# A change to a kernel

A Trainium2 kernel in raw Bass. Each change is traced through the code before it is run; then its result is given, and at the end why.

## The inputs

From the reference program:

~~~python
kernel_name = 'mk_conv_seq_d2_conv_nchw512_r2_a267be'
~~~

The reference program's inputs, by name, type and shape:

~~~text
x: float32 [8, 256, 32, 32]
L0_conv_gamma: float32 [256]
L0_conv_beta: float32 [256]
L0_conv_w_qkv: float32 [768, 256]
L0_conv_b_qkv: float32 [768]
L0_conv_w_proj: float32 [256, 256]
L0_conv_b_proj: float32 [256]
L1_conv_gn_w: float32 [256]
L1_conv_gn_b: float32 [256]
L1_conv_qkv_w: float32 [768, 256]
L1_conv_proj_w: float32 [256, 256]
L1_conv_proj_b: float32 [256]
~~~

## The kernel

This version passes the check below. Parts that the changes do not touch are left out, as marked.

~~~python
from contextlib import ExitStack
import numpy as np
import concourse.bass as bass
from concourse import mybir
F32 = mybir.dt.float32
F32R = mybir.dt.float32r
ALU = mybir.AluOpType
ACT = mybir.ActivationFunctionType
AX = mybir.AxisListType
LAYERS, B, C, S = 2, 8, 256, 1024
HEADS, GROUPS = 8, 32
EPS = 1e-5
HD = C // HEADS
SCALE = float(HD) ** -0.5
P = 128
CT = C // P
HG = HEADS // CT
NT = S // P
HALF = 512
NH = S // HALF
BLOCKS = LAYERS * B
SLOTS = BLOCKS * CT
UNITS = NH * NT * HG
KROWS = 3 * HD
MROW = KROWS
POOLED = 7
ADDS = POOLED - 1
QUARTERS = 2 * NH
STAGE_DMAS = 2 * 3
MAX_BANKS = 3
MAX_GROUP = HG * NH
LEAD = 4
AHEAD = NT * HG + LEAD
LATER = 1
PV_AT = 3
DENSE_AT = 1
SUMS_AT = 8
ROW_AT = 6
STATS_AT = 13
GN_AT = 20
NORMALISE_AT = 25
LOOP_FROM, LOOP_SLOTS = 1, 4
LOOPS = (SLOTS - 4) // LOOP_SLOTS
class Slot:
    def __init__(self, n, j, phase):
        self.n, self.j = n, j
        self.g = phase % 2
        self.qk = phase % 2
        self.v = (phase // 2) % 2
        self.phase = phase
def plain(n):
    return Slot(n, n // 2, n % 4)
def looped(i, k):
    return Slot(LOOP_SLOTS * i + LOOP_FROM + k, 2 * i + (LOOP_FROM + k) // 2, (LOOP_FROM + k) % 4)
def run_slots(eng, slot):
    slot(plain(0), first=True)
    with eng.Fori(0, LOOPS) as i:
        for k in range(LOOP_SLOTS):
            slot(looped(i, k))
    for n in range(LOOP_FROM + LOOPS * LOOP_SLOTS, SLOTS):
        slot(plain(n), has_next=n + 1 < SLOTS, has_second=n + 2 < SLOTS)
def max_unit_at(n, u):
    w = AHEAD + u
    return (n, w) if w < UNITS else (n + 1, w - UNITS)
def max_row_at(n, u):
    e = (AHEAD + u - ROW_AT) // MAX_GROUP
    return (n, e) if e < NT else (n + 1, e - NT)
def max_bank(u):
    return u % MAX_BANKS if u < UNITS - 1 else (u + 1) % MAX_BANKS
def attention_layers(nc, x, w_qkv, w_proj, pars, bias_v, bias_proj, ident_in, group_in, out):
    nc.disable_value_cache = True
    ctx = ExitStack()
    with ctx:
        def sb(name, shape, dt=F32):
            return ctx.enter_context(nc.sbuf_tensor(name, shape, dt))
        def bank(name):
            return ctx.enter_context(nc.psum_tensor(name, [P, HALF], F32))
        def sem(name):
            return ctx.enter_context(nc.semaphore(name))
        between = nc.dram_tensor("between", [B, CT, P, S], F32).ap()
        wq = sb("wq", [P, CT, 3 * C])
# ... lines 82 to 85 left out
        ident = sb("ident", [P, P])
        group = sb("group", [P, P])
        ones = sb("ones", [P, HD])
        eps = sb("eps", [P, CT])
        neg_half = sb("neg_half", [P, CT])
        xn = sb("xn", [P, CT, S])
        stats = sb("stats", [P, CT, NH, 6])
        mv = sb("mv", [P, CT, QUARTERS, 2])
        sq4 = sb("sq4", [P, CT, QUARTERS])
        inv_count = sb("inv_count", [P, CT, QUARTERS])
# ... lines 96 to 99 left out
        gn_a = sb("gn_a", [P, CT])
        gn_c = sb("gn_c", [P, CT])
        stage = {w: sb("stage_" + w, [P, S], F32R) for w in ("qh", "ql", "kh", "kl")}
        qs = [sb(f"qs{b}", [P, HG, S], F32R) for b in range(2)]
        ks = [sb(f"ks{b}", [P, HG, S], F32R) for b in range(2)]
# ... lines 105 to 115 left out
        ps_m = [bank(f"ps_m{b}") for b in range(MAX_BANKS)]
        ps_v = bank("ps_v")
        ps_d = bank("ps_d")
        ps_a = bank("ps_a")
        loaded = sem("constants_loaded")
        weights = sem("weights_loaded")
        wproj_loaded = sem("wproj_loaded")
        x_loaded = sem("x_loaded")
        res_loaded = sem("res_loaded")
        stored = sem("stored")
        staged = [sem(f"staged_head{h}") for h in range(HG)]
        const_dve = sem("const_dve")
        bn_done = sem("bn_done")
        mv_done = sem("mv_done")
        gm_ready = sem("gm_ready")
        gm_done = sem("gm_done")
        gn_step = sem("gn_step")
        xn_done = sem("xn_done")
        qk_ready = sem("qk_ready")
        qkh_done = sem("qkh_done")
        qkl_done = sem("qkl_done")
        v_ready = sem("v_ready")
        v_done = sem("v_done")
        proj_ready = sem("proj_ready")
# ... lines 140 to 150 left out
        raw_done = sem("raw_done")
        divide_step = sem("divide_step")
        norm_done = sem("norm_done")
        block = ctx.enter_context(nc.Block())
        @block.sync
        def _(sp):
            sp.dma_start(ident[:, :], ident_in).then_inc(loaded, 16)
            sp.dma_start(group[:, :], group_in).then_inc(loaded, 16)
            def load_block(layer, src, image, parity):
                for ct in range(CT):
                    sp.dma_start(xn[:, ct, :], src[image, ct]).then_inc(x_loaded, 16)
                sp.dma_start(par[:, parity, :], pars[layer]).then_inc(x_loaded, 16)
            def load_weights(layer):
                sp.dma_start(wq[:, :, :], w_qkv[layer]).then_inc(weights, 16)
                sp.dma_start(bv[:, :], bias_v[layer]).then_inc(weights, 16)
            def load_residual(layer, src, image):
                for ct in range(CT):
                    sp.dma_start(res[:, NH * ct:NH * ct + NH, :],
                                 src[image, ct].rearrange("p (h s) -> p h s", h=NH)).then_inc(res_loaded, 16)
                sp.dma_start(bp[:, :], bias_proj[layer]).then_inc(res_loaded, 16)
            def store_block(dst, j, image):
                for piece in range(CT * NH):
                    sp.wait_ge(proj_done, CT * NH * j + piece + 1)
                    h, ct = piece // CT, piece % CT
                    sp.dma_start(dst[image, ct][:, h * HALF:(h + 1) * HALF],
                                 res[:, NH * ct + h, :]).then_inc(stored, 16)
            def stage_slot(n, b):
                sp.wait_ge(qkl_done, 4 * n + 4)
                for h in range(HG):
                    for dst, parts in ((ks[b], ("kh", "kl", "kh")), (qs[b], ("qh", "qh", "ql"))):
                        for r, part in enumerate(parts):
                            sp.dma_start(dst[HD * r:HD * (r + 1), h, :].bitcast(F32),
                                         stage[part][HD * h:HD * (h + 1), :].bitcast(F32)).then_inc(staged[h], 16)
            load_block(0, x, 0, 0)
            load_weights(0)
            sp.dma_start(wp[:, :, :], w_proj[0]).then_inc(wproj_loaded, 16)
            stage_slot(0, 0)
            stage_slot(1, 1)
            sp.wait_ge(qk_ready, 8)
            load_block(0, x, 1, 1)
            def body(i, next_layer, done_layer):
                nsrc = x if next_layer == 0 else between
                dsrc, ddst = (x, between) if done_layer == 0 else (between, out)
                for k in range(LOOP_SLOTS):
                    s = looped(i, k)
                    if s.g == 0:
                        sp.wait_ge(qk_ready, 4 * (2 * s.j + 2))
                        if isinstance(i, int) and s.j == B - 1:
                            sp.wait_ge(v_done, 4 * B)
                            load_weights(1)
                            sp.wait_ge(weights, 64)
                        load_block(next_layer, nsrc, s.j + 1 - B * next_layer, 1 - s.v)
                    sp.wait_ge(st_ready, UNITS * s.n)
                    stage_slot(s.n + 1, 1 - s.qk)
                    if s.g == 1:
                        if not (isinstance(s.j, int) and s.j == 0):
                            sp.wait_ge(stored, 16 * CT * NH * s.j)
                        load_residual(done_layer, dsrc, s.j - B * done_layer)
                        continue
                    store_block(ddst, s.j - 1, s.j - 1 - B * done_layer)
                    if isinstance(i, int) and s.j == B:
                        sp.dma_start(wp[:, :, :], w_proj[1]).then_inc(wproj_loaded, 16)
                        sp.wait_ge(wproj_loaded, 32)
            turn = B // 2 - 1
# ... lines 215 to 233 left out
        def _(pe):
# ... lines 235 to 241 left out
            def scores_t(s, u):
                hf, t, h = u // (NT * HG), u // HG % NT, u % HG
                if not (isinstance(s.n, int) and UNITS * s.n + u < 2):
                    pe.wait_ge(exp_done, UNITS * s.n + u - 1)
                if t == 0:
                    pe.wait_ge(mrow_done, NT * s.n + HG * hf + h + 1)
                pe.matmul(ps_t[u % 2][:, :], ks[s.qk][0:KROWS + 1, h, t * P:(t + 1) * P],
                          qs[s.qk][0:KROWS + 1, h, hf * HALF:(hf + 1) * HALF],
                          start=True, stop=True).then_inc(st_ready, 1)
# ... lines 251 to 263 left out
            def max_rows(n, e, sums, stats_done=None):
                pe.wait_ge(neg_done, NT * n + e + 1)
                aux_free(NT * n + e, sums, stats_done)
                for t in range(NT // NH):
                    mm = pe.matmul(ps_a[MROW:MROW + 1, t * P:(t + 1) * P], neg_max[:, e % 2, t:t + 1],
                                   ident[:, :], start=True, stop=True)
                mm.then_inc(mrow_ready, 1)
            def weighted_values(s, hf, t):
                half = NH * s.n + hf
                pe.wait_ge(exp_done, HG * (NT * half + t + 1))
                if t == 0:
                    if not (isinstance(half, int) and half == 0):
                        pe.wait_ge(raw_done, half)
                    if hf == 0:
                        pe.wait_ge(v_done, 4 * s.j + 4)
                for h in range(HG):
                    c = (s.g * HG + h) * HD
                    mm = pe.matmul(ps_v[HD * h:HD * (h + 1), :], v[s.v][:, t, c:c + HD],
                                   pt[t % 4][:, h, :], start=(t == 0), stop=(t == NT - 1))
                mm.then_inc(pv_done, 1)
            def sums(s, hf, mrows):
                half = NH * s.n + hf
                pe.wait_ge(pool_added, ADDS * half + ADDS)
                aux_free(mrows, half)
                tiles = [pt[t % 4] for t in range(POOLED, NT)] + [acc[hf]]
                for k, tile in enumerate(tiles):
                    for h in range(HG):
                        mm = pe.matmul(ps_a[HD * h:HD * (h + 1), :], ones[:, :], tile[:, h, :],
                                       start=(k == 0), stop=(k == len(tiles) - 1))
                mm.then_inc(sum_ready, 1)
            def project_qk(g, r, kt):
                which, hf = r // NH, r % NH
                c = which * C + g * P
                mm = pe.matmul(ps_d[:, :], wq[:, kt, c:c + P], xn[:, kt, hf * HALF:(hf + 1) * HALF],
                               start=(kt == 0), stop=(kt == CT - 1))
                if kt == CT - 1:
                    mm.then_inc(qk_ready, 1)
            def project_v(r, t):
                for kt in range(CT):
                    mm = pe.matmul(ps_d[:, t * C:(t + 1) * C], xn[:, kt, (2 * r + t) * P:(2 * r + t + 1) * P],
                                   wq[:, kt, 2 * C:3 * C], start=(kt == 0), stop=(kt == CT - 1))
                if t == 1:
                    mm.then_inc(v_ready, 1)
            def project_out(piece, kt):
                hf, ct = piece // CT, piece % CT
                mm = pe.matmul(ps_d[:, :], wp[:, kt, ct * P:(ct + 1) * P],
                               att[:, kt, hf * HALF:(hf + 1) * HALF], start=(kt == 0), stop=(kt == CT - 1))
                if kt == CT - 1:
                    mm.then_inc(proj_ready, 1)
            def group_stats(j, mrows, nsums):
                pe.wait_ge(mv_done, MV_STEPS * (j + 1))
                aux_free(mrows, nsums)
                for quarter in range(QUARTERS):
                    mm = pe.matmul(ps_a[:, 0:2 * CT], group[:, :], mv[:, :, quarter, :],
                                   start=(quarter == 0), stop=(quarter == QUARTERS - 1))
                mm.then_inc(gm_ready, 1)
            def dense(s, u, first, has_next, has_second):
                step = u // HG
                r, part = step // 2 % 4, step % 2
                if step < UNITS // HG // 2:
# ... lines 324 to 331 left out
                    if s.g == 1 and has_second:
                        if part == 0:
                            if r == 0:
                                pe.wait_ge(qkl_done, 4 * (s.n + 1) + 4)
                            else:
                                pe.wait_ge(v_done, 4 * (s.j + 1) + r)
                        project_v(r, part)
                elif has_second:
                    if part == 0:
                        if r:
                            pe.wait_ge(qkl_done, 4 * (s.n + 2) + r)
                        elif s.g == 1:
                            pe.wait_ge(v_done, 4 * (s.j + 1) + 4)
                        else:
                            pe.wait_ge(xn_done, CT * (s.j + 2))
                            if not first:
                                pe.wait_ge(proj_done, 4 * s.j)
                    project_qk(s.g, r, part)
                elif not has_next and step >= LAST_OUT:
                    piece, part = (step - LAST_OUT) // 2, (step - LAST_OUT) % 2
                    if part == 0:
                        pe.wait_ge(proj_done, 4 * s.j + piece)
                        pe.wait_ge(norm_done, NH * s.n + 1)
                    project_out(piece, part)
            def slot(s, first=False, has_next=True, has_second=True):
                prev = None if first else Slot(s.n - 1, s.j - (1 - s.g), (s.phase + 3) % 4)
                sums_before = NH * s.n - (not first)
                rows_before = NT * s.n + HG
                stats_done = 1 if first else None
                for u in range(UNITS):
                    scores_t(s, u)
                    if has_next or AHEAD + u < UNITS:
                        scores_for_max(s.n, s.qk, u)
                    if u % MAX_GROUP == ROW_AT and (has_next or max_row_at(0, u)[0] == 0):
                        max_rows(*max_row_at(s.n, u), sums_before, stats_done)
                        rows_before, stats_done = rows_before + 1, None
                    if u == SUMS_AT and not first:
                        sums(prev, NH - 1, rows_before)
                        sums_before = sums_before + 1
                    if u == SUMS_AT + UNITS // NH:
                        sums(s, 0, rows_before)
                        sums_before = sums_before + 1
                    if s.g == 0 and has_second and u == GN_AT:
                        group_stats(s.j + 1, rows_before, sums_before)
                        stats_done = s.j + 2
                    if u % HG == DENSE_AT:
                        dense(s, u, first, has_next, has_second)
                    if u % HG == PV_AT:
                        done = u // HG - 1
                        if done >= 0:
                            weighted_values(s, done // NT, done % NT)
                        elif not first:
                            weighted_values(prev, NH - 1, NT - 1)
            pe.wait_ge(loaded, 32)
            pe.wait_ge(const_dve, CONSTANTS)
            group_stats(0, 0, 0)
            pe.wait_ge(weights, 32)
            pe.wait_ge(wproj_loaded, 16)
            pe.wait_ge(xn_done, CT)
            for r in range(4):
                if r:
                    pe.wait_ge(qkl_done, r)
                for kt in range(CT):
                    project_qk(0, r, kt)
            for r in range(4):
                if r == 0:
                    pe.wait_ge(qkl_done, 4)
                else:
                    pe.wait_ge(v_done, r)
                for t in range(2):
                    project_v(r, t)
            for w in range(AHEAD):
                scores_for_max(-1, 1, w - AHEAD + UNITS)
                if w % MAX_GROUP == 0 and w // MAX_GROUP < 4:
                    r = w // MAX_GROUP
                    if r == 0:
                        pe.wait_ge(v_done, 4)
                    else:
                        pe.wait_ge(qkl_done, 4 + r)
                    for kt in range(CT):
                        project_qk(1, r, kt)
                if w % MAX_GROUP == 3 and w > MAX_GROUP:
                    max_rows(0, w // MAX_GROUP - 1, 0, 1)
            run_slots(pe, slot)
            last = plain(SLOTS - 1)
            weighted_values(last, NH - 1, NT - 1)
            sums(last, NH - 1, NT * SLOTS)
            for piece in range(CT, CT * NH):
                pe.wait_ge(proj_done, 4 * (BLOCKS - 1) + piece)
                if piece == CT:
                    pe.wait_ge(norm_done, NH * SLOTS)
                for kt in range(CT):
                    project_out(piece, kt)
        @block.scalar
        def _(act):
# ... lines 427 to 440 left out
            def max_row(n, b, e):
                hf, h = e // HG, e % HG
                act.wait_ge(mrow_ready, NT * n + e + 1)
                act.activation(qs[b][MROW:MROW + 1, h, hf * HALF:(hf + 1) * HALF], ps_a[MROW:MROW + 1, :],
                               ACT.Identity).then_inc(mrow_done, 1)
            def values_out(half):
                act.wait_ge(pv_done, NT * half + NT)
                if not (isinstance(half, int) and half == 0):
                    act.wait_ge(norm_done, half)
                act.activation(raw[:, :], ps_v[:, :], ACT.Identity).then_inc(raw_done, 1)
            def qk_high(n, g, parity, r):
                which, hf = r // NH, r % NH
                if r == 0 and not (isinstance(n, int) and n == 0):
                    for h in range(HG):
                        act.wait_ge(staged[h], 16 * STAGE_DMAS * n)
                act.wait_ge(qk_ready, 4 * n + r + 1)
                dst = stage["qh" if which == 0 else "kh"]
                act.activation(dst[:, hf * HALF:(hf + 1) * HALF], ps_d[:, :], ACT.Identity,
                               bias=par[:, parity, 4 + 2 * which + g:5 + 2 * which + g]).then_inc(qkh_done, 1)
            def group_stats_out(j):
                act.wait_ge(gm_ready, j + 1)
                act.activation(gm[:, :, :], ps_a[:, 0:2 * CT].rearrange("p (c k) -> p c k", c=CT),
                               ACT.Identity).then_inc(gm_done, 1)
            def normalise(j, ct):
                act.wait_ge(gn_step, GN_STEPS * (j + 1))
                act.activation(xn[:, ct, :], xn[:, ct, :], ACT.Identity, scale=gn_a[:, ct:ct + 1],
                               bias=gn_c[:, ct:ct + 1]).then_inc(xn_done, 1)
            def slot(s, first=False, has_next=True, has_second=True):
                for u in range(UNITS):
                    exp(s, u)
                    if u == PV_AT + LATER and not first:
                        values_out(NH * s.n - 1)
                    if u == PV_AT + LATER + UNITS // NH:
                        values_out(NH * s.n)
                    row = u - LATER
                    if row % MAX_GROUP == ROW_AT and (has_next or max_row_at(0, row)[0] == 0):
                        n, e = max_row_at(s.n, row)
                        max_row(n, s.qk if e >= HG else 1 - s.qk, e)
                    if s.g == 0 and has_second and u == GN_AT + LATER:
                        group_stats_out(s.j + 1)
                    if s.g == 0 and has_second and (u - NORMALISE_AT) // 2 in range(CT) and u % 2 == 1:
                        normalise(s.j + 1, (u - NORMALISE_AT) // 2)
                    if has_second and u >= UNITS // 2 and u % (2 * HG) == DENSE_AT + HG + LATER:
                        qk_high(s.n + 2, s.g, 1 - s.v, (u - UNITS // 2) // (2 * HG))
            group_stats_out(0)
            for ct in range(CT):
                normalise(0, ct)
            for r in range(4):
                qk_high(0, 0, 0, r)
            for r in range(4):
                qk_high(1, 1, 0, r)
                if r:
# ... lines 493 to 495 left out
            values_out(NH * SLOTS - 1)
        @block.vector
        def _(dve):
            dve.memset(ones[:, :], 1.0).then_inc(const_dve, 1)
            dve.memset(neg_half[:, :], -0.5).then_inc(const_dve, 1)
            dve.memset(eps[:, :], EPS).then_inc(const_dve, 1)
            dve.memset(inv_count[:, :, :], QUARTERS / S).then_inc(const_dve, 1)
            for b in range(2):
                dve.memset(ks[b][MROW:MROW + 1, :, :].bitcast(F32), 1.0).then_inc(const_dve, 1)
                dve.memset(qs[b][MROW:MROW + 1, :, :].bitcast(F32), 0.0).then_inc(const_dve, 1)
            def max_unit(slot_n, u):
                n, w = max_unit_at(slot_n, u)
                e, t, kf = w // MAX_GROUP, w // NH % (NT // NH), w % NH
                dve.wait_ge(sm_ready, UNITS * n + w + 1)
                if w % MAX_GROUP == 0 and not (isinstance(n, int) and NT * n + e < 2):
                    dve.wait_ge(neg_done, NT * n + e - 1)
                dve.tensor_reduce(raw_max[:, e % 2, t, kf:kf + 1], ps_m[max_bank(u)][:, :], AX.X, ALU.max)\
                   .then_inc(max_done, 1)
                if w % MAX_GROUP == MAX_GROUP - 1:
                    dve.wait_ge(max_done, UNITS * n + w + 1)
                    if not (isinstance(n, int) and NT * n + e < 2):
                        dve.wait_ge(mrow_ready, NT * n + e - 1)
                    dve.tensor_reduce(neg_max[:, e % 2, :], raw_max[:, e % 2, :, :], AX.X, ALU.max,
                                      negate=True).then_inc(neg_done, 1)
            def qk_low(n, g, parity, r):
                which, hf = r // NH, r % NH
                cols = slice(hf * HALF, (hf + 1) * HALF)
                hi, lo = (stage["qh"], stage["ql"]) if which == 0 else (stage["kh"], stage["kl"])
                dve.wait_ge(qkh_done, 4 * n + r + 1)
                dve.scalar_tensor_tensor(out=lo[:, cols], in0=ps_d[:, :],
                                         scalar=par[:, parity, 4 + 2 * which + g:5 + 2 * which + g],
                                         in1=hi[:, cols].bitcast(F32), op0=ALU.add,
                                         op1=ALU.subtract).then_inc(qkl_done, 1)
            def v_out(j, parity, r):
                dve.wait_ge(v_ready, 4 * j + r + 1)
                dve.tensor_tensor(v[parity][:, 2 * r:2 * r + 2, :], ps_d[:, :].rearrange("p (t c) -> p t c", t=2),
                                  bv[:, :].rearrange("p (t c) -> p t c", t=2), ALU.add).then_inc(v_done, 1)
            def channel_stats(j, part):
                ct, hf = part // NH, part % NH
                if part == 0:
                    dve.wait_ge(x_loaded, 48 * (j + 1))
                dve.bn_stats(stats[:, ct, hf, :], xn[:, ct, hf * HALF:(hf + 1) * HALF]).then_inc(bn_done, 1)
            def divide(half, g, hf, step):
                if step == 0:
                    dve.wait_ge(sum_ready, half + 1)
                    dve.transpose(turned[:, :], ps_a[:, :]).then_inc(divide_step, 1)
                elif step == 1:
                    dve.wait_ge(divide_step, 3 * half + 1)
                    dve.reciprocal(rden[:, :], turned[:, 0:HALF:HD]).then_inc(divide_step, 1)
                elif step == 2:
                    dve.wait_ge(divide_step, 3 * half + 2)
                    dve.transpose(ps_a[:, :], rden[:, :].unsqueeze(2).to_broadcast([P, HALF // HD, HD]))\
                       .then_inc(divide_step, 1)
                else:
                    dve.wait_ge(raw_done, half + 1)
                    dve.wait_ge(divide_step, 3 * half + 3)
                    dve.tensor_tensor(att[:, g, hf * HALF:(hf + 1) * HALF], raw[:, :], ps_a[:, :],
                                      ALU.mult).then_inc(norm_done, 1)
            def project_out(j, piece):
                hf, ct = piece // CT, piece % CT
                if piece == 0:
                    dve.wait_ge(res_loaded, 48 * (j + 1))
                dve.wait_ge(proj_ready, 4 * j + piece + 1)
                r = res[:, NH * ct + hf, :]
                dve.scalar_tensor_tensor(out=r, in0=ps_d[:, :], scalar=bp[:, ct:ct + 1], in1=r,
                                         op0=ALU.add, op1=ALU.add).then_inc(proj_done, 1)
            def slot(s, first=False, has_next=True, has_second=True):
                for u in range(UNITS):
                    if has_next or AHEAD + u < UNITS:
                        max_unit(s.n, u)
                    step = u - SUMS_AT - LATER
                    if step in range(DIVIDE_STEPS) and not first:
                        divide(NH * s.n - 1, 1 - s.g, NH - 1, step)
                    step -= UNITS // NH
                    if step in range(DIVIDE_STEPS):
                        if s.g == 0 and not first and step == DIVIDE_STEPS - 1:
                            dve.wait_ge(proj_ready, 4 * s.j)
                        divide(NH * s.n, s.g, 0, step)
                    if s.g == 0 and has_second and u - STATS_AT in range(CT * NH):
                        channel_stats(s.j + 1, u - STATS_AT)
                    if u % (2 * HG) == DENSE_AT + HG + LATER:
                        r = u // (2 * HG) % 4
                        if u < UNITS // 2 and s.g == 0 and not first:
                            project_out(s.j - 1, r)
                        if u < UNITS // 2 and s.g == 1 and has_second:
                            v_out(s.j + 1, 1 - s.v, r)
                        if not has_next and (u - LATER) // HG > LAST_OUT:
                            project_out(s.j, ((u - LATER) // HG - LAST_OUT) // 2)
                    if has_second and u >= UNITS // 2 and u % (2 * HG) == DENSE_AT + HG + 2 * LATER:
                        qk_low(s.n + 2, s.g, 1 - s.v, (u - UNITS // 2) // (2 * HG))
            for part in range(CT * NH):
                channel_stats(0, part)
            for r in range(4):
                qk_low(0, 0, 0, r)
            dve.wait_ge(weights, 32)
            for r in range(4):
                v_out(0, 0, r)
            for w in range(AHEAD):
                max_unit(-1, w - AHEAD + UNITS)
                if w % MAX_GROUP == 2 and w // MAX_GROUP < 4:
                    qk_low(1, 1, 0, w // MAX_GROUP)
            run_slots(dve, slot)
            for step in range(DIVIDE_STEPS):
                divide(NH * SLOTS - 1, 1, NH - 1, step)
            for piece in range(CT, CT * NH):
                project_out(BLOCKS - 1, piece)
        @block.gpsimd
        def _(pool):
            def mean_square(j):
                pool.wait_ge(bn_done, CT * NH * (j + 1))
                parts = stats[:, :, :, :].rearrange("p c h (o k) -> p c (h o) k", o=2)
                mean, m2 = parts[:, :, :, 1], parts[:, :, :, 2]
                pool.tensor_tensor(sq4[:, :, :], mean, mean, ALU.mult).then_inc(mv_done, 1)
                pool.tensor_tensor(mv[:, :, :, 1], m2, inv_count[:, :, :], ALU.mult).then_inc(mv_done, 1)
                pool.tensor_copy(mv[:, :, :, 0], mean).then_inc(mv_done, 1)
                pool.wait_ge(mv_done, MV_STEPS * j + 3)
                pool.tensor_tensor(mv[:, :, :, 1], mv[:, :, :, 1], sq4[:, :, :], ALU.add).then_inc(mv_done, 1)
            def scale_and_shift(j, parity):
                pool.wait_ge(gm_done, j + 1)
                step = [0]
                def then(ins):
                    ins.then_inc(gn_step, 1)
                    step[0] += 1
                    pool.wait_ge(gn_step, GN_STEPS * j + step[0])
                then(pool.tensor_tensor(sq[:, :], gm[:, :, 0], gm[:, :, 0], ALU.mult))
                then(pool.tensor_tensor(var[:, :], gm[:, :, 1], sq[:, :], ALU.subtract))
                then(pool.tensor_tensor(var[:, :], var[:, :], eps[:, :], ALU.add))
                then(pool.tensor_tensor(rstd[:, :], var[:, :], neg_half[:, :], ALU.pow))
                then(pool.tensor_tensor(gn_a[:, :], rstd[:, :], par[:, parity, 0:2], ALU.mult))
                then(pool.tensor_tensor(sq[:, :], gm[:, :, 0], gn_a[:, :], ALU.mult))
                then(pool.tensor_tensor(gn_c[:, :], par[:, parity, 2:4], sq[:, :], ALU.subtract))
            def add(half, hf, t):
                pool.wait_ge(exp_done, HG * (NT * half + t + 1))
                if t == 1:
                    if not (isinstance(half, int) and half < NH):
                        pool.wait_ge(sum_ready, half - 1)
                    a = pt[0]
                else:
                    pool.wait_ge(pool_added, ADDS * half + t - 1)
                    a = acc[hf]
                pool.tensor_tensor(acc[hf][:, :, :], a[:, :, :], pt[t % 4][:, :, :], ALU.add).then_inc(pool_added, 1)
            def slot(s, first=False, has_next=True, has_second=True):
                for hf in range(NH):
                    for t in range(1, POOLED):
                        add(NH * s.n + hf, hf, t)
                        if s.g == 0 and has_second and hf == 0 and t == 2:
                            mean_square(s.j + 1)
                        if s.g == 0 and has_second and hf == 0 and t == 3:
                            scale_and_shift(s.j + 1, 1 - s.v)
            pool.wait_ge(const_dve, CONSTANTS)
            mean_square(0)
            scale_and_shift(0, 0)
            run_slots(pool, slot)
MV_STEPS = 4
GN_STEPS = 7
DIVIDE_STEPS = 4
LAST_OUT = 12
CONSTANTS = 8
_OUT = (B, C, 32, 32)
def kernel(x, L0_conv_gamma, L0_conv_beta, L0_conv_w_qkv, L0_conv_b_qkv, L0_conv_w_proj, L0_conv_b_proj,
           L1_conv_gn_w, L1_conv_gn_b, L1_conv_qkv_w, L1_conv_proj_w, L1_conv_proj_b):
# ... lines 657 to 668 left out
    arrays = {
# ... lines 670 to 674 left out
        "bias_v_dram": np.stack([np.ascontiguousarray(np.broadcast_to(np.tile(bias[2], HALF // C), (P, HALF)))
# ... lines 676 to 682 left out
    args = [nc.dram_tensor(name, a.shape, F32, kind="ExternalInput").ap() for name, a in arrays.items()]
    out = nc.dram_tensor("out_dram", [B, CT, P, S], F32, kind="ExternalOutput").ap()
# ... lines 685 to 688 left out
~~~

## The check

Each version is built for the chip and then run in the instruction-level simulator with its race detector on. The run must end, and the outputs must be finite and agree with the reference within bounds. A version can fail by a data race, a semaphore race, a deadlock, NaN or inf, wrong values, a read of memory that it has not written, or a refusal by the build. The simulator fills memory that was never written with NaN and refuses most reads of bytes that still belong to an earlier tile. The race detector takes semaphore waits and drains, with what follows from them, as order. Queue order serves between TensorE's matmuls and transposes, except in the row-tile case below; on another engine it does not order a compute instruction's write after an earlier compute instruction's read, whatever the distance. It also counts as data races, when nothing orders them, two engines on one PSUM bank and 32-partition quadrant, reads included; two matmuls from different row tiles of one tiling mode into one bank and quadrant; and two Pool instructions in which different Q7 cores both read or both write the same 16 partitions, the cores being counted from each operand's start partition. A wait on an engine's compute instruction covers its earlier compute instructions. Most reads of SBUF or PSUM bytes last written under another tensor's name are refused, padding included.

## Change 1, to the kernel above

~~~diff
--- before.py
+++ after.py
@@ -34,11 +34,12 @@
 LATER = 1
 PV_AT = 3
 DENSE_AT = 1
-SUMS_AT = 8
-ROW_AT = 6
-STATS_AT = 13
-GN_AT = 20
-NORMALISE_AT = 25
+SUMS_AT = 9
+ROW_AT = 7
+DIVIDE_AT = (1, 2, 2, 3)
+STATS_AT = (17, 19, 25, 27)
+GN_AT = 36
+NORMALISE_AT = (50, 52, 54, 58)
 LOOP_FROM, LOOP_SLOTS = 1, 4
 LOOPS = (SLOTS - 4) // LOOP_SLOTS
 class Slot:
@@ -58,7 +59,7 @@
         for k in range(LOOP_SLOTS):
             slot(looped(i, k))
     for n in range(LOOP_FROM + LOOPS * LOOP_SLOTS, SLOTS):
-        slot(plain(n), has_next=n + 1 < SLOTS, has_second=n + 2 < SLOTS)
+        slot(plain(n), has_next=n + 1 < SLOTS, has_second=n + 2 < SLOTS, has_third=n + 3 < SLOTS)
 def max_unit_at(n, u):
     w = AHEAD + u
     return (n, w) if w < UNITS else (n + 1, w - UNITS)
@@ -88,7 +89,7 @@
         ones = sb("ones", [P, HD])
         eps = sb("eps", [P, CT])
         neg_half = sb("neg_half", [P, CT])
-        xn = sb("xn", [P, CT, S])
+        xn = [sb(f"xn{b}", [P, CT, S]) for b in range(2)]
         stats = sb("stats", [P, CT, NH, 6])
         mv = sb("mv", [P, CT, QUARTERS, 2])
         sq4 = sb("sq4", [P, CT, QUARTERS])
@@ -124,7 +125,8 @@
         res_loaded = sem("res_loaded")
         stored = sem("stored")
         staged = [sem(f"staged_head{h}") for h in range(HG)]
-        const_dve = sem("const_dve")
+        constants_set = sem("constants_set")
+        ones_row_set = sem("ones_row_set")
         bn_done = sem("bn_done")
         mv_done = sem("mv_done")
         gm_ready = sem("gm_ready")
@@ -151,14 +153,13 @@
         raw_done = sem("raw_done")
         divide_step = sem("divide_step")
         norm_done = sem("norm_done")
+        start_banks = [ps_d] + ps_m
         block = ctx.enter_context(nc.Block())
         @block.sync
         def _(sp):
-            sp.dma_start(ident[:, :], ident_in).then_inc(loaded, 16)
-            sp.dma_start(group[:, :], group_in).then_inc(loaded, 16)
             def load_block(layer, src, image, parity):
                 for ct in range(CT):
-                    sp.dma_start(xn[:, ct, :], src[image, ct]).then_inc(x_loaded, 16)
+                    sp.dma_start(xn[parity][:, ct, :], src[image, ct]).then_inc(x_loaded, 16)
                 sp.dma_start(par[:, parity, :], pars[layer]).then_inc(x_loaded, 16)
             def load_weights(layer):
                 sp.dma_start(wq[:, :, :], w_qkv[layer]).then_inc(weights, 16)
@@ -182,24 +183,27 @@
                             sp.dma_start(dst[HD * r:HD * (r + 1), h, :].bitcast(F32),
                                          stage[part][HD * h:HD * (h + 1), :].bitcast(F32)).then_inc(staged[h], 16)
             load_block(0, x, 0, 0)
+            sp.dma_start(group[:, :], group_in).then_inc(loaded, 16)
+            sp.dma_start(ident[:, :], ident_in).then_inc(loaded, 16)
             load_weights(0)
+            sp.wait_ge(x_loaded, 48)
+            load_block(0, x, 1, 1)
             sp.dma_start(wp[:, :, :], w_proj[0]).then_inc(wproj_loaded, 16)
             stage_slot(0, 0)
             stage_slot(1, 1)
-            sp.wait_ge(qk_ready, 8)
-            load_block(0, x, 1, 1)
             def body(i, next_layer, done_layer):
                 nsrc = x if next_layer == 0 else between
                 dsrc, ddst = (x, between) if done_layer == 0 else (between, out)
                 for k in range(LOOP_SLOTS):
                     s = looped(i, k)
-                    if s.g == 0:
-                        sp.wait_ge(qk_ready, 4 * (2 * s.j + 2))
-                        if isinstance(i, int) and s.j == B - 1:
-                            sp.wait_ge(v_done, 4 * B)
-                            load_weights(1)
-                            sp.wait_ge(weights, 64)
-                        load_block(next_layer, nsrc, s.j + 1 - B * next_layer, 1 - s.v)
+                    if isinstance(i, int) and s.n == 2 * B - 2:
+                        sp.wait_ge(qk_ready, 4 * 2 * B)
+                        sp.wait_ge(v_done, 4 * B)
+                        load_weights(1)
+                        sp.wait_ge(weights, 64)
+                    if s.g == 1:
+                        sp.wait_ge(qkl_done, 4 * (2 * s.j + 2))
+                        load_block(next_layer, nsrc, s.j + 2 - B * next_layer, s.v)
                     sp.wait_ge(st_ready, UNITS * s.n)
                     stage_slot(s.n + 1, 1 - s.qk)
                     if s.g == 1:
@@ -291,16 +295,16 @@
                         mm = pe.matmul(ps_a[HD * h:HD * (h + 1), :], ones[:, :], tile[:, h, :],
                                        start=(k == 0), stop=(k == len(tiles) - 1))
                 mm.then_inc(sum_ready, 1)
-            def project_qk(g, r, kt):
+            def project_qk(g, parity, r, kt, bank=ps_d):
                 which, hf = r // NH, r % NH
                 c = which * C + g * P
-                mm = pe.matmul(ps_d[:, :], wq[:, kt, c:c + P], xn[:, kt, hf * HALF:(hf + 1) * HALF],
+                mm = pe.matmul(bank[:, :], wq[:, kt, c:c + P], xn[parity][:, kt, hf * HALF:(hf + 1) * HALF],
                                start=(kt == 0), stop=(kt == CT - 1))
                 if kt == CT - 1:
                     mm.then_inc(qk_ready, 1)
-            def project_v(r, t):
+            def project_v(parity, r, t, bank=ps_d):
                 for kt in range(CT):
-                    mm = pe.matmul(ps_d[:, t * C:(t + 1) * C], xn[:, kt, (2 * r + t) * P:(2 * r + t + 1) * P],
+                    mm = pe.matmul(bank[:, t * C:(t + 1) * C], xn[parity][:, kt, (2 * r + t) * P:(2 * r + t + 1) * P],
                                    wq[:, kt, 2 * C:3 * C], start=(kt == 0), stop=(kt == CT - 1))
                 if t == 1:
                     mm.then_inc(v_ready, 1)
@@ -335,7 +339,7 @@
                                 pe.wait_ge(qkl_done, 4 * (s.n + 1) + 4)
                             else:
                                 pe.wait_ge(v_done, 4 * (s.j + 1) + r)
-                        project_v(r, part)
+                        project_v(1 - s.v, r, part)
                 elif has_second:
                     if part == 0:
                         if r:
@@ -343,21 +347,21 @@
                         elif s.g == 1:
                             pe.wait_ge(v_done, 4 * (s.j + 1) + 4)
                         else:
-                            pe.wait_ge(xn_done, CT * (s.j + 2))
+                            pe.wait_ge(xn_done, CT * NH * (s.j + 2))
                             if not first:
                                 pe.wait_ge(proj_done, 4 * s.j)
-                    project_qk(s.g, r, part)
+                    project_qk(s.g, 1 - s.v, r, part)
                 elif not has_next and step >= LAST_OUT:
                     piece, part = (step - LAST_OUT) // 2, (step - LAST_OUT) % 2
                     if part == 0:
                         pe.wait_ge(proj_done, 4 * s.j + piece)
                         pe.wait_ge(norm_done, NH * s.n + 1)
                     project_out(piece, part)
-            def slot(s, first=False, has_next=True, has_second=True):
+            def slot(s, first=False, has_next=True, has_second=True, has_third=True):
                 prev = None if first else Slot(s.n - 1, s.j - (1 - s.g), (s.phase + 3) % 4)
                 sums_before = NH * s.n - (not first)
                 rows_before = NT * s.n + HG
-                stats_done = 1 if first else None
+                stats_done = None
                 for u in range(UNITS):
                     scores_t(s, u)
                     if has_next or AHEAD + u < UNITS:
@@ -371,9 +375,9 @@
                     if u == SUMS_AT + UNITS // NH:
                         sums(s, 0, rows_before)
                         sums_before = sums_before + 1
-                    if s.g == 0 and has_second and u == GN_AT:
-                        group_stats(s.j + 1, rows_before, sums_before)
-                        stats_done = s.j + 2
+                    if s.g == 1 and has_third and u == GN_AT:
+                        group_stats(s.j + 2, rows_before, sums_before)
+                        stats_done = s.j + 3
                     if u % HG == DENSE_AT:
                         dense(s, u, first, has_next, has_second)
                     if u % HG == PV_AT:
@@ -383,35 +387,30 @@
                         elif not first:
                             weighted_values(prev, NH - 1, NT - 1)
             pe.wait_ge(loaded, 32)
-            pe.wait_ge(const_dve, CONSTANTS)
             group_stats(0, 0, 0)
             pe.wait_ge(weights, 32)
             pe.wait_ge(wproj_loaded, 16)
-            pe.wait_ge(xn_done, CT)
+            pe.wait_ge(xn_done, CT * NH)
             for r in range(4):
-                if r:
-                    pe.wait_ge(qkl_done, r)
                 for kt in range(CT):
-                    project_qk(0, r, kt)
+                    project_qk(0, 0, r, kt, start_banks[r])
             for r in range(4):
-                if r == 0:
-                    pe.wait_ge(qkl_done, 4)
-                else:
-                    pe.wait_ge(v_done, r)
+                pe.wait_ge(qkl_done, r + 1)
                 for t in range(2):
-                    project_v(r, t)
+                    project_v(0, r, t, start_banks[r])
+            group_stats(1, 0, 0)
+            pe.wait_ge(v_done, 4)
+            pe.wait_ge(ones_row_set, 2)
             for w in range(AHEAD):
                 scores_for_max(-1, 1, w - AHEAD + UNITS)
                 if w % MAX_GROUP == 0 and w // MAX_GROUP < 4:
                     r = w // MAX_GROUP
-                    if r == 0:
-                        pe.wait_ge(v_done, 4)
-                    else:
+                    if r:
                         pe.wait_ge(qkl_done, 4 + r)
                     for kt in range(CT):
-                        project_qk(1, r, kt)
+                        project_qk(1, 0, r, kt)
                 if w % MAX_GROUP == 3 and w > MAX_GROUP:
-                    max_rows(0, w // MAX_GROUP - 1, 0, 1)
+                    max_rows(0, w // MAX_GROUP - 1, 0, 2)
             run_slots(pe, slot)
             last = plain(SLOTS - 1)
             weighted_values(last, NH - 1, NT - 1)
@@ -448,24 +447,25 @@
                 if not (isinstance(half, int) and half == 0):
                     act.wait_ge(norm_done, half)
                 act.activation(raw[:, :], ps_v[:, :], ACT.Identity).then_inc(raw_done, 1)
-            def qk_high(n, g, parity, r):
+            def qk_high(n, g, parity, r, bank=ps_d):
                 which, hf = r // NH, r % NH
                 if r == 0 and not (isinstance(n, int) and n == 0):
                     for h in range(HG):
                         act.wait_ge(staged[h], 16 * STAGE_DMAS * n)
                 act.wait_ge(qk_ready, 4 * n + r + 1)
                 dst = stage["qh" if which == 0 else "kh"]
-                act.activation(dst[:, hf * HALF:(hf + 1) * HALF], ps_d[:, :], ACT.Identity,
+                act.activation(dst[:, hf * HALF:(hf + 1) * HALF], bank[:, :], ACT.Identity,
                                bias=par[:, parity, 4 + 2 * which + g:5 + 2 * which + g]).then_inc(qkh_done, 1)
             def group_stats_out(j):
                 act.wait_ge(gm_ready, j + 1)
                 act.activation(gm[:, :, :], ps_a[:, 0:2 * CT].rearrange("p (c k) -> p c k", c=CT),
                                ACT.Identity).then_inc(gm_done, 1)
-            def normalise(j, ct):
+            def normalise(j, parity, part):
+                ct, cols = part // NH, slice(part % NH * HALF, (part % NH + 1) * HALF)
                 act.wait_ge(gn_step, GN_STEPS * (j + 1))
-                act.activation(xn[:, ct, :], xn[:, ct, :], ACT.Identity, scale=gn_a[:, ct:ct + 1],
-                               bias=gn_c[:, ct:ct + 1]).then_inc(xn_done, 1)
-            def slot(s, first=False, has_next=True, has_second=True):
+                act.activation(xn[parity][:, ct, cols], xn[parity][:, ct, cols], ACT.Identity,
+                               scale=gn_a[:, ct:ct + 1], bias=gn_c[:, ct:ct + 1]).then_inc(xn_done, 1)
+            def slot(s, first=False, has_next=True, has_second=True, has_third=True):
                 for u in range(UNITS):
                     exp(s, u)
                     if u == PV_AT + LATER and not first:
@@ -473,20 +473,23 @@
                     if u == PV_AT + LATER + UNITS // NH:
                         values_out(NH * s.n)
                     row = u - LATER
-                    if row % MAX_GROUP == ROW_AT and (has_next or max_row_at(0, row)[0] == 0):
+                    if row % MAX_GROUP == ROW_AT and not (first and row < 0) and (has_next or max_row_at(0, row)[0] == 0):
                         n, e = max_row_at(s.n, row)
-                        max_row(n, s.qk if e >= HG else 1 - s.qk, e)
-                    if s.g == 0 and has_second and u == GN_AT + LATER:
-                        group_stats_out(s.j + 1)
-                    if s.g == 0 and has_second and (u - NORMALISE_AT) // 2 in range(CT) and u % 2 == 1:
-                        normalise(s.j + 1, (u - NORMALISE_AT) // 2)
+                        max_row(n, s.qk if max_row_at(0, row)[0] == 0 else 1 - s.qk, e)
+                    if s.g == 1 and has_third and u == GN_AT + LATER:
+                        group_stats_out(s.j + 2)
+                    if s.g == 1 and has_third and u in NORMALISE_AT:
+                        normalise(s.j + 2, s.v, NORMALISE_AT.index(u))
                     if has_second and u >= UNITS // 2 and u % (2 * HG) == DENSE_AT + HG + LATER:
                         qk_high(s.n + 2, s.g, 1 - s.v, (u - UNITS // 2) // (2 * HG))
             group_stats_out(0)
-            for ct in range(CT):
-                normalise(0, ct)
+            for part in range(CT * NH):
+                normalise(0, 0, part)
             for r in range(4):
-                qk_high(0, 0, 0, r)
+                qk_high(0, 0, 0, r, start_banks[r])
+            group_stats_out(1)
+            for part in range(CT * NH):
+                normalise(1, 1, part)
             for r in range(4):
                 qk_high(1, 1, 0, r)
                 if r:
@@ -496,13 +499,6 @@
             values_out(NH * SLOTS - 1)
         @block.vector
         def _(dve):
-            dve.memset(ones[:, :], 1.0).then_inc(const_dve, 1)
-            dve.memset(neg_half[:, :], -0.5).then_inc(const_dve, 1)
-            dve.memset(eps[:, :], EPS).then_inc(const_dve, 1)
-            dve.memset(inv_count[:, :, :], QUARTERS / S).then_inc(const_dve, 1)
-            for b in range(2):
-                dve.memset(ks[b][MROW:MROW + 1, :, :].bitcast(F32), 1.0).then_inc(const_dve, 1)
-                dve.memset(qs[b][MROW:MROW + 1, :, :].bitcast(F32), 0.0).then_inc(const_dve, 1)
             def max_unit(slot_n, u):
                 n, w = max_unit_at(slot_n, u)
                 e, t, kf = w // MAX_GROUP, w // NH % (NT // NH), w % NH
@@ -517,24 +513,24 @@
                         dve.wait_ge(mrow_ready, NT * n + e - 1)
                     dve.tensor_reduce(neg_max[:, e % 2, :], raw_max[:, e % 2, :, :], AX.X, ALU.max,
                                       negate=True).then_inc(neg_done, 1)
-            def qk_low(n, g, parity, r):
+            def qk_low(n, g, parity, r, bank=ps_d):
                 which, hf = r // NH, r % NH
                 cols = slice(hf * HALF, (hf + 1) * HALF)
                 hi, lo = (stage["qh"], stage["ql"]) if which == 0 else (stage["kh"], stage["kl"])
                 dve.wait_ge(qkh_done, 4 * n + r + 1)
-                dve.scalar_tensor_tensor(out=lo[:, cols], in0=ps_d[:, :],
+                dve.scalar_tensor_tensor(out=lo[:, cols], in0=bank[:, :],
                                          scalar=par[:, parity, 4 + 2 * which + g:5 + 2 * which + g],
                                          in1=hi[:, cols].bitcast(F32), op0=ALU.add,
                                          op1=ALU.subtract).then_inc(qkl_done, 1)
-            def v_out(j, parity, r):
+            def v_out(j, parity, r, bank=ps_d):
                 dve.wait_ge(v_ready, 4 * j + r + 1)
-                dve.tensor_tensor(v[parity][:, 2 * r:2 * r + 2, :], ps_d[:, :].rearrange("p (t c) -> p t c", t=2),
+                dve.tensor_tensor(v[parity][:, 2 * r:2 * r + 2, :], bank[:, :].rearrange("p (t c) -> p t c", t=2),
                                   bv[:, :].rearrange("p (t c) -> p t c", t=2), ALU.add).then_inc(v_done, 1)
-            def channel_stats(j, part):
+            def channel_stats(j, parity, part):
                 ct, hf = part // NH, part % NH
                 if part == 0:
                     dve.wait_ge(x_loaded, 48 * (j + 1))
-                dve.bn_stats(stats[:, ct, hf, :], xn[:, ct, hf * HALF:(hf + 1) * HALF]).then_inc(bn_done, 1)
+                dve.bn_stats(stats[:, ct, hf, :], xn[parity][:, ct, hf * HALF:(hf + 1) * HALF]).then_inc(bn_done, 1)
             def divide(half, g, hf, step):
                 if step == 0:
                     dve.wait_ge(sum_ready, half + 1)
@@ -559,20 +555,19 @@
                 r = res[:, NH * ct + hf, :]
                 dve.scalar_tensor_tensor(out=r, in0=ps_d[:, :], scalar=bp[:, ct:ct + 1], in1=r,
                                          op0=ALU.add, op1=ALU.add).then_inc(proj_done, 1)
-            def slot(s, first=False, has_next=True, has_second=True):
+            def slot(s, first=False, has_next=True, has_second=True, has_third=True):
                 for u in range(UNITS):
                     if has_next or AHEAD + u < UNITS:
                         max_unit(s.n, u)
-                    step = u - SUMS_AT - LATER
-                    if step in range(DIVIDE_STEPS) and not first:
-                        divide(NH * s.n - 1, 1 - s.g, NH - 1, step)
-                    step -= UNITS // NH
-                    if step in range(DIVIDE_STEPS):
-                        if s.g == 0 and not first and step == DIVIDE_STEPS - 1:
-                            dve.wait_ge(proj_ready, 4 * s.j)
-                        divide(NH * s.n, s.g, 0, step)
-                    if s.g == 0 and has_second and u - STATS_AT in range(CT * NH):
-                        channel_stats(s.j + 1, u - STATS_AT)
+                    for step, at in enumerate(DIVIDE_AT):
+                        if u == SUMS_AT + at and not first:
+                            divide(NH * s.n - 1, 1 - s.g, NH - 1, step)
+                        if u == SUMS_AT + UNITS // NH + at:
+                            if s.g == 0 and not first and step == len(DIVIDE_AT) - 1:
+                                dve.wait_ge(proj_ready, 4 * s.j)
+                            divide(NH * s.n, s.g, 0, step)
+                    if s.g == 1 and has_third and u in STATS_AT:
+                        channel_stats(s.j + 2, s.v, STATS_AT.index(u))
                     if u % (2 * HG) == DENSE_AT + HG + LATER:
                         r = u // (2 * HG) % 4
                         if u < UNITS // 2 and s.g == 0 and not first:
@@ -584,18 +579,20 @@
                     if has_second and u >= UNITS // 2 and u % (2 * HG) == DENSE_AT + HG + 2 * LATER:
                         qk_low(s.n + 2, s.g, 1 - s.v, (u - UNITS // 2) // (2 * HG))
             for part in range(CT * NH):
-                channel_stats(0, part)
+                channel_stats(0, 0, part)
             for r in range(4):
-                qk_low(0, 0, 0, r)
+                qk_low(0, 0, 0, r, start_banks[r])
             dve.wait_ge(weights, 32)
             for r in range(4):
-                v_out(0, 0, r)
+                v_out(0, 0, r, start_banks[r])
+            for part in range(CT * NH):
+                channel_stats(1, 1, part)
             for w in range(AHEAD):
                 max_unit(-1, w - AHEAD + UNITS)
                 if w % MAX_GROUP == 2 and w // MAX_GROUP < 4:
                     qk_low(1, 1, 0, w // MAX_GROUP)
             run_slots(dve, slot)
-            for step in range(DIVIDE_STEPS):
+            for step in range(len(DIVIDE_AT)):
                 divide(NH * SLOTS - 1, 1, NH - 1, step)
             for piece in range(CT, CT * NH):
                 project_out(BLOCKS - 1, piece)
@@ -634,23 +631,29 @@
                     pool.wait_ge(pool_added, ADDS * half + t - 1)
                     a = acc[hf]
                 pool.tensor_tensor(acc[hf][:, :, :], a[:, :, :], pt[t % 4][:, :, :], ALU.add).then_inc(pool_added, 1)
-            def slot(s, first=False, has_next=True, has_second=True):
+            def slot(s, first=False, has_next=True, has_second=True, has_third=True):
                 for hf in range(NH):
                     for t in range(1, POOLED):
                         add(NH * s.n + hf, hf, t)
-                        if s.g == 0 and has_second and hf == 0 and t == 2:
-                            mean_square(s.j + 1)
-                        if s.g == 0 and has_second and hf == 0 and t == 3:
-                            scale_and_shift(s.j + 1, 1 - s.v)
-            pool.wait_ge(const_dve, CONSTANTS)
+                        if s.g == 1 and has_third and hf == 0 and t == 4:
+                            mean_square(s.j + 2)
+                        if s.g == 1 and has_third and hf == 1 and t == 1:
+                            scale_and_shift(s.j + 2, s.v)
+            for tile, value in ((ones, 1.0), (neg_half, -0.5), (eps, EPS)):
+                pool.memset(tile[:, :], value).then_inc(constants_set, 1)
+            pool.memset(inv_count[:, :, :], QUARTERS / S).then_inc(constants_set, 1)
+            pool.wait_ge(constants_set, 4)
             mean_square(0)
             scale_and_shift(0, 0)
+            for b in range(2):
+                pool.memset(ks[b][MROW:MROW + 1, :, :].bitcast(F32), 1.0).then_inc(ones_row_set, 1)
+                pool.wait_ge(ones_row_set, b + 1)
+            mean_square(1)
+            scale_and_shift(1, 1)
             run_slots(pool, slot)
 MV_STEPS = 4
 GN_STEPS = 7
-DIVIDE_STEPS = 4
 LAST_OUT = 12
-CONSTANTS = 8
 _OUT = (B, C, 32, 32)
 def kernel(x, L0_conv_gamma, L0_conv_beta, L0_conv_w_qkv, L0_conv_b_qkv, L0_conv_w_proj, L0_conv_b_proj,
            L1_conv_gn_w, L1_conv_gn_b, L1_conv_qkv_w, L1_conv_proj_w, L1_conv_proj_b):
~~~

### Trace

1. The diff, in order.
 - Constants: SUMS_AT 9, ROW_AT 7, DIVIDE_AT, STATS_AT, GN_AT 36, NORMALISE_AT; `has_third` is added.
 - `xn` becomes two tiles. `const_dve` becomes `constants_set` and `ones_row_set`. `start_banks = [ps_d] + ps_m`.
 - SP: `load_block` writes `xn[parity]`; the prologue is reordered; `load_weights(1)` moves to a test on n = 14; block loads move to g == 1 slots with j + 2.
 - PE: projections take a parity and a bank; `xn_done` counts 4 per block; group stats move to g == 1; the prologue uses four banks and adds `group_stats(1)`.
 - ACT: `normalise` runs in four parts; `max_row` accepts row -1 except in the first slot.
 - DVE: memsets removed; `divide` and `channel_stats` re-timed.
 - Pool: now makes the constants and the ones row of `ks`; the zero row of `qs` is gone; `mean_square` and `scale_and_shift` are re-timed.

2. Sizes: UNITS = 64, MAX_GROUP = 8, AHEAD = 36, SLOTS = 32, LOOPS = 7 (slots 1 to 28 looped). The second `xn` adds 8 KiB per partition. The large tiles visible or implied (stage 16, qs 32, ks 32, xn 16, wq 6 KiB, and the value, probability and residual buffers) come to roughly 191 KiB against about 208 KiB usable. No tight sum arises.

3. ROW_AT = 7. PE issues `max_rows` at u = 7, 15, ..., 63. At u = 7, e = 36//8 = 4; at u = 63, e = 92//8 = 11, which is (n+1, 3). The prologue issues e = 0..3 at w = 11, 19, 27, 35. ACT uses row = u - 1: rows -1, 7, ..., 55. Row -1 gives e = 28//8 = 3 of slot n, matching PE's u = 63 in the slot before. In slot 0 it is skipped because the prologue owns e = 3. Buffer choice: row -1 has slot part 0, so `qs[s.qk]`; row 39 gives (n+1, 0), so `1 - s.qk`. Last slot: PE issues 7..31 and ACT rows -1..31, e = 3..7. Eight per slot on both sides.

4. Can `scores_t` hang on the later row? h = 3 at u = 3 waits for `mrow_done` NT·n+4, and ACT gives it at u = 0 after exp 0, which needs only e = 0. At u = 35, e = 7 comes from PE u = 31 and ACT u = 32. DVE's `neg_max` for that e is ready at u = 27. No cycle.

5. ps_a bookkeeping. `rows_before` starts at NT·n+4, which is right with u = 63 counted; it is NT·n+5 at `sums` (u = 9) and NT·n+8 at u = 36. `sums_before` is 2n-1 until u = 9 (2n in slot 0), then 2n until u = 41. `group_stats` at 36 passes (8n+8, 2n); the next `max_rows`, at 39, carries `stats_done = s.j + 3`, the count after block j+2. The body of `aux_free` is left out; its arguments agree with the true counts. ACT reads at 37, before any need at 39.

6. DIVIDE_AT = (1, 2, 2, 3): steps 1 and 2 share a u, but enumerate keeps their order and each retains its `divide_step` wait. `turned` is rewritten only after `sum_ready`, which PE issues after its ps_a guard.

7. Double-buffered `xn`: does the DMA of block j+2 overwrite bytes still in use? It targets parity s.v in slot 2j+1 after `qkl_done >= 4*(2*s.j+2)`, slots through 2j+1. PE reads block j for v(j), then qk(2j+1), in slot 2j-1; that low-part increment follows both on PE. DVE and ACT readers of `par[:, s.v]` are covered by the same count. Trip j = 0: `qkl_done` 8, the prologue's total. Middle, j = 6 at slot 13: block 8. Last, j = 13 at slot 27: block 15. Slot 29 has `has_third` false. All sixteen blocks load once, and `x_loaded` 48(j+3) fits.

8. Layer turn. With i = 3, the g == 1 slots load blocks 8 and 9, the same two as the old g == 0 form, so `nsrc` is still right. Image 0 of `between` at slot 13: SP waited for stored 64·5 in slot 11, so it has landed.

9. Weights: block 8 now loads before `load_weights(1)`, so `xn_done` no longer orders PE's reads of `wq` behind that DMA. Does PE at slot 14, u = 33 read old weights? SP at n = 14 waits `qk_ready` 64 and `v_done` 32 (all layer 0 readers done in slot 13), loads, waits `weights` 64, and only then runs `stage_slot(15)`. PE begins scores for slot 15 at u = 28, before u = 33, and these read DMA-written `qs`/`ks`. The wait on `staged` there is in the left-out `scores_for_max`, but `staged` has no other printed PE consumer. The order then holds through SP: the Trainium skill states that a full completion count means the data landed.

10. Prologue banks. qk r goes to bank r; v r waits `qkl_done` r+1, which follows ACT's and DVE's reads of that bank. Each v bank has two column groups with start flags; by the Trainium skill's PSUM page a later start clears bits, not data, and the first group is already complete. `v_done` 4 precedes the first ps_m score and the ps_d projection of slot 1. `group_stats(1)` rewrites ps_a after `xn_done` 4, later on ACT than `group_stats_out(0)`.

11. Prologue cycle? DVE v_out, then stats(1); Pool ones rows, then `mean_square(1)`; PE `group_stats(1)`; ACT out; Pool `scale_and_shift(1)`; ACT normalise; qk_high(1). Each link waits only on earlier ones. `max_rows(0, ..., 0, 2)` matches `gm_done` 2. Slot 0 waits `xn_done` 8, which both normalisations give.

12. Pool hazards. The `ks` row memset starts at partition 96, so its core differs from that of full-height instructions. Before it, the last `then` waits `gn_step` 7; after each memset comes `wait_ge(ones_row_set, b + 1)`. Ordered on both sides. `ones` reaches PE through `mv_done`. A float32 memset in SBUF is legal there.

13. Re-timed statistics. `stats` is rewritten by DVE at 17 after PE consumed the previous `mv_done` and fed DVE. `mv`: Pool waited `gm_done` for the previous block. `gm` and `gn_a`: ACT waited for all of `gn_step` before normalising, and Pool's `gm_done` wait covers ACT's earlier normalise. Pool stalls after add t = 4 until DVE u = 27; tile 9 on ACT at u = 36 can need add 5, later than that. `scale_and_shift` after add(1, 1) needs exps to u = 39 and `gm_done` from 37, before ACT u = 50. No cycle.

14. Removed zero of `qs` row 96. `scores_t` reads it only after `mrow_done` for that head and half. `scores_for_max` is left out; if it read the row, steady-state slots would carry stale maxima from slot n-2 into the new maximum, so the passing behaviour implies it uses KROWS rows. That does not rest on the zeros.

15. Weighing: no printed fault. The riskiest access is PE's first read of layer 1 `wq` at slot 14, closed by `sp.wait_ge(weights, 64)` ahead of `stage_slot(15, ...)`. The second is the uninitialised `qs` row, closed by `mrow_done`. A pass is expected.

Verdict before the run: it passes the check (chance of passing: 84 in 100).

### Result

The version passed the check.

## Why change 1 passed

A near version failed with a data race:

~~~text
RaceCondition: Serialization hazard (Pool instruction with Q7 core 0 writing SBUF partitions 96-111 then Pool instruction with Q7 core 6 writing SBUF partitions 96-111): the earlier instruction is Pool instruction #22 and engine Pool is only synchronized with Pool instructions through #20 when the current instruction issues; two Q7 cores both reading, or both writing, the same 16 SBUF partitions at the same time can corrupt data and hang the Pool engine (seen on trn2 hardware). Make the Pool engine wait for the earlier instruction's completion before it issues the current one.
Earlier instruction:
[cut]
~~~

From that version to this one:

~~~diff
--- before.py
+++ after.py
@@ -474,7 +474,7 @@
                         values_out(NH * s.n)
                     row = u - LATER
-                    if row % MAX_GROUP == ROW_AT and (has_next or max_row_at(0, row)[0] == 0):
+                    if row % MAX_GROUP == ROW_AT and not (first and row < 0) and (has_next or max_row_at(0, row)[0] == 0):
                         n, e = max_row_at(s.n, row)
-                        max_row(n, s.qk if e >= HG else 1 - s.qk, e)
+                        max_row(n, s.qk if max_row_at(0, row)[0] == 0 else 1 - s.qk, e)
                     if s.g == 1 and has_third and u == GN_AT + LATER:
                         group_stats_out(s.j + 2)
@@ -648,4 +648,5 @@
             for b in range(2):
                 pool.memset(ks[b][MROW:MROW + 1, :, :].bitcast(F32), 1.0).then_inc(ones_row_set, 1)
+                pool.wait_ge(ones_row_set, b + 1)
             mean_square(1)
             scale_and_shift(1, 1)
~~~

The place most easily broken is Pool's new prologue. The row memsets `pool.memset(ks[b][MROW:MROW + 1, :, :].bitcast(F32), 1.0)` start at partition 96, so by the message's count Q7 core 0 writes partitions 96-111. `mean_square(1)` then opens with a full-height write of `sq4`, where core 6 writes them.

The near version lacks `pool.wait_ge(ones_row_set, b + 1)`. It also differs in two ACT lines, the condition and the buffer choice of `max_row`; they issue no Pool instruction, so they are not what this message reports. Its message names core 0, then core 6, both writing 96-111, with Pool synchronised only through #20 and the earlier instruction being #22. The earlier one must be a row memset, since no other printed Pool instruction starts at partition 96; the later one is likely that `sq4` write, as the text is cut before naming them. The `bn_done` wait between them counts DVE work that never waits for the memset. PE's `pe.wait_ge(ones_row_set, 2)` does not hold Pool.

The rule comes from the message: two Pool instructions whose different cores both read, or both write, the same 16 partitions need a completion wait. The Trainium skill agrees that consecutive Pool instructions are no barrier between cores. With the wait, b = 0 needs count 1 and b = 1 needs 2, so both memsets finish first. On the other side, the last `then` in `scale_and_shift(0, 0)` waits for `gn_step` 7. In the starting kernel these memsets ran on `dve`, so Pool had no write starting at partition 96 here.

The trace in hindsight. The forecast was right. Step 12 decided it: it set the row start at 96 against full-height instructions and closed both sides with `gn_step` 7 and `wait_ge(ones_row_set, b + 1)`. Step 9 rested on the left-out `scores_for_max` for the `staged` wait, step 14 on a guess about its row range, step 5 on the left-out `aux_free`, and step 2's total on unprinted buffers. The pass settles for the simulator the doubts over layer 1 `wq`, the dropped zero row of `qs` and the space; the chip was not run.

To carry over. When memsets of a single row at a nonzero start partition move to Pool, find the next full-height Pool instruction on either side and check that Pool itself waits for completion between them; a wait on another engine does not serve.
